# A change to a kernel

A Trainium2 kernel in raw Bass. Each change is traced through the code before it is run; then its result is given, and at the end why.

## The inputs

From the reference program:

~~~python
kernel_name = 'mk_seq_preln_d1_jaxref_r4_85541d'
_drawn_inputs = setup_inputs
def setup_inputs(seed: int=0):
    np.random.seed(seed)
    _w = jnp.asarray
    def _L0_attn_setup():
        import jax, jax.numpy as jnp
        import numpy as np
        B, T, D, H = (64, 128, 256, 256)
        key = jax.random.key(seed)
        k1, k2, k3 = jax.random.split(key, 3)
        scale = 0.02
        return {'x': jax.random.normal(k1, (B, T, D), dtype=jnp.float32), 'Wi': jax.random.normal(k2, (H, D), dtype=jnp.float32) * scale, 'bi': jnp.zeros((H,), dtype=jnp.float32), 'Wh': jax.random.normal(k3, (H, H), dtype=jnp.float32) * scale, 'bh': jnp.zeros((H,), dtype=jnp.float32)}
    _L0_attn_in = _L0_attn_setup()
    def _L0_ffn_setup():
        import jax, jax.numpy as jnp
        import numpy as np
        B, T, D = (4, 512, 256)
        H, DH, E, SEL = (8, 64, 5, 2)
        def _topk_mask(logits, k):
            _, idx = jax.lax.top_k(logits, k)
            return jnp.sum(jax.nn.one_hot(idx, logits.shape[-1], dtype=logits.dtype), axis=-2)
        key = jax.random.key(seed)
        ks = jax.random.split(key, 7)
        s = 0.02
        x = jax.random.normal(ks[0], (B, T, D), dtype=jnp.float32)
        Wq = jax.random.normal(ks[1], (D, H * DH), dtype=jnp.float32) * s
        Wk = jax.random.normal(ks[2], (D, H * DH), dtype=jnp.float32) * s
        Ws = jax.random.normal(ks[3], (D, H * E), dtype=jnp.float32) * s
        Wd = jax.random.normal(ks[4], (D, H * E), dtype=jnp.float32) * s
        Wv = jax.random.normal(ks[5], (E, D, DH), dtype=jnp.float32) * s
        Wo = jax.random.normal(ks[6], (E, DH, D), dtype=jnp.float32) * s
        return {'x': x, 'Wq': Wq, 'Wk': Wk, 'Ws': Ws, 'Wd': Wd, 'Wv': Wv, 'Wo': Wo}
    _L0_ffn_in = _L0_ffn_setup()
    _d = {'L0_attn_x': _L0_attn_in['x'], 'L0_attn_Wi': _L0_attn_in['Wi'], 'L0_attn_bi': _L0_attn_in['bi'], 'L0_attn_Wh': _L0_attn_in['Wh'], 'L0_attn_bh': _L0_attn_in['bh'], 'L0_ffn_Wq': _L0_ffn_in['Wq'], 'L0_ffn_Wk': _L0_ffn_in['Wk'], 'L0_ffn_Ws': _L0_ffn_in['Ws'], 'L0_ffn_Wd': _L0_ffn_in['Wd'], 'L0_ffn_Wv': _L0_ffn_in['Wv'], 'L0_ffn_Wo': _L0_ffn_in['Wo']}
    _x0 = _d['L0_attn_x']
    _d['L0_attn_x'] = jax.random.normal(jax.random.fold_in(jax.random.key(seed), 1), (2, 2048, 256), dtype=_x0.dtype)
    del _x0
    return _d
def setup_inputs(seed=0):
    import zlib
    import numpy as np
    out = dict(_drawn_inputs(seed))
    spreads = {'L0_attn_bi': (0.0, 0.1), 'L0_attn_bh': (0.0, 0.1)}
    factors = {'L0_ffn_Wq': 8.0,
     'L0_ffn_Wk': 8.0,
     'L0_ffn_Ws': 7.448,
     'L0_ffn_Wd': 5.795,
     'L0_ffn_Wv': 2.752,
     'L0_ffn_Wo': 2.773}
    for name, (base, spread) in spreads.items():
        noise = np.random.default_rng([zlib.crc32(name.encode()), seed]).standard_normal(out[name].shape)
        drawn = base * np.exp(spread * noise) if base else spread * noise
        out[name] = jnp.asarray(drawn.astype(out[name].dtype))
    for name, factor in factors.items():
        out[name] = (out[name] * factor).astype(out[name].dtype)
    return out
~~~

## The kernel

This version passes the check below. Parts that the changes do not touch are left out, as marked.

~~~python
from contextlib import ExitStack
import concourse.bass as bass
from concourse import mybir
F32 = mybir.dt.float32
F32R = mybir.dt.float32r
I32 = mybir.dt.int32
ALU = mybir.AluOpType
ACT = mybir.ActivationFunctionType
AX = mybir.AxisListType
P = 128
B, T, D = 2, 2048, 256
DC = D // P
H, DH, E, SEL = 8, 64, 5, 2
EPS = 1e-5
C = P // B
L = T // C
WARM = 16
TOLERANCE = 2.0 ** -21
JT = T // P
XV = E * DH
GL = 2 * H * E
PAIRS = H // 2
def build(nc, x, wi_t, wh_t, bi, bh, wq, wk, w_tok, wo, out):
    dram = {
        name: nc.dram_tensor(name, shape, F32, kind="Internal").ap()
# ... lines 26 to 31 left out
    with ExitStack() as ctx:
        ident = ctx.enter_context(nc.sbuf_tensor("ident", [P, P], F32))
        gates = ctx.enter_context(nc.sbuf_tensor("gates", [P, B * JT, 2 * H, E], F32))
        prepare(nc, dram, x, wi_t, wh_t, bi, bh, w_tok, ident, gates)
        attend(nc, dram, wq, wk, wo, ident, gates, out)
def rsqrt(v, link, y, var, tmp, tmp_bits, var_bits, y_bits):
    link(v.tensor_scalar(tmp_bits, var_bits, 1, None, ALU.logical_shift_right))
    link(v.tensor_scalar(y_bits, tmp_bits, -1.0, float(0x5F3759DF), ALU.mult, ALU.add))
    for _ in range(3):
        link(v.tensor_tensor(tmp, y, y, ALU.mult))
        link(v.tensor_tensor(tmp, tmp, var, ALU.mult))
        link(v.tensor_scalar(tmp, tmp, -0.5, 1.5, ALU.mult, ALU.add))
        link(v.tensor_tensor(y, y, tmp, ALU.mult))
def prepare(nc, dram, x, wi_t, wh_t, bi, bh, w_tok, ident, gates):
    with ExitStack() as ctx:
        def sb(name, shape, dt=F32):
            return ctx.enter_context(nc.sbuf_tensor(name, shape, dt))
        def psum(name):
            return ctx.enter_context(nc.psum_tensor(name, [P, 512], F32))
        def sem(name):
            return ctx.enter_context(nc.semaphore(name))
# ... lines 53 to 91 left out
        G = L // 4
        GROUPS = [2, 3, 0, 1]
        GJ = G // 2
        ROUTED = [(0, GJ), (GJ, 2 * GJ), (2 * GJ, 3 * GJ), (3 * GJ, JT - 1), (JT - 1, JT)]
        PARTS = [(0, G // 2), (G // 2, G), (G, 2 * G), (2 * G, 3 * G), (3 * G, L)]
        PAIR_ORDER = [j for g in GROUPS for j in range(g * G // 2, (g + 1) * G // 2)]
        count = [0]
        def logit_of(t):
            return logit[:, (t % B) * JT + t // B].rearrange("p g e -> p (g e)")
        def counted(ins):
            count[0] += 1
            ins.then_inc(dve, 1)
        def link(ins):
            counted(ins)
            nc.vector.wait_ge(dve, count[0])
# ... lines 107 to 119 left out
        with nc.Block() as block:
# ... lines 121 to 149 left out
            def _(pool):
                nc.gpsimd.memset(ident[:], 0.0).then_inc(ident_zero, 1)
                pool.wait_ge(ident_zero, 1)
                nc.gpsimd.affine_select(out=ident[:], in_=ident[:], compare_op=ALU.not_equal, fill=1.0,
                                        base=0, pattern=[[-1, P]], channel_multiplier=1).then_inc(ident_ok, 1)
                for e in range(E):
                    nc.gpsimd.memset(rank[:, :, :, e], float(e)).then_inc(ranks_zero, 1)
                for n, (lo, hi) in enumerate(PARTS):
                    pool.wait_ge(norm2_known, n + 1)
                    for s in range(lo, hi):
                        nc.gpsimd.tensor_scalar(xn[:, s, :], x_sb[:, s, :], mean[:, s:s + 1], rstd[:, s:s + 1],
                                                ALU.subtract, ALU.mult).then_inc(norm2, 1)
# ... lines 162 to 182 left out
                def start_states(steps):
                    dve_eng.wait_ge(h_ready, 2 * steps)
                    for k in range(DC):
                        last = v.tensor_copy(
                            h_t[:, k, 0, :].rearrange("p (b c) -> p b c", b=B)[:, :, 1:C],
                            h_t[:, k, L, :].rearrange("p (b c) -> p b c", b=B)[:, :, 0:C - 1])
                        last.then_inc(started, 1)
# ... lines 190 to 243 left out
                def transpose_pair(n, j, normed, done):
                    for s2 in range(2):
                        for k in range(DC):
                            last = nc.tensor.transpose(
                                normed[n % 2][:, (2 * k + s2) * P:(2 * k + s2 + 1) * P],
                                xn[:, 2 * j + s2, k * P:(k + 1) * P], ident[:])
                    last.then_inc(done, 1)
                def transposes1(lo, hi):
                    for n in range(lo, hi):
                        pe.wait_ge(norm1, 2 * n + 2)
                        if n >= 2 and n - 2 < 2 * GJ:
                            pe.wait_ge(tp1_act, n - 1)
                        elif n >= 2 and n % 2 == 0:
                            pe.wait_ge(tp1_act, 2 * GJ + (n - 2 * GJ) // 2)
                        elif n >= 2:
                            pe.wait_ge(tp1_dve, (n - 2 * GJ) // 2)
                        transpose_pair(n, PAIR_ORDER[n], tp, tp1)
                def x_part(q, s, alone=False):
                    for m in range(DC):
                        for k in range(DC):
                            last = nc.tensor.matmul(z[q % 2][m][:, 0:P], wi_sb[:, k, m * P:(m + 1) * P],
                                                    xn_t[:, k, s, :], start=(k == 0),
                                                    stop=alone and k == DC - 1)
                        if alone:
                            last.then_inc(z_ready, 1)
                def h_part(parity, steps, slot):
                    for k in range(DC):
                        pe.wait_ge(h_ready, steps * 2 - 1 + k)
                        for m in range(DC):
                            last = nc.tensor.matmul(z[parity][m][:, 0:P], wh_sb[:, k, m * P:(m + 1) * P],
                                                    h_t[:, k, slot, :], start=False, stop=(k == DC - 1))
                            if k == DC - 1:
                                last.then_inc(z_ready, 1)
                def sweep(steps):
                    with pe.Fori(0, L // 2 - 1) as i:
                        h_part(0, i * 2 + steps, i * 2)
                        x_part(1, i * 2 + 1)
                        h_part(1, i * 2 + (steps + 1), i * 2 + 1)
                        x_part(0, i * 2 + 2)
                    h_part(0, steps + (L - 2), L - 2)
                    x_part(1, L - 1)
                    h_part(1, steps + (L - 1), L - 1)
# ... lines 286 to 321 left out
                def back_to_rows(s):
                    if s >= 2:
                        pe.wait_ge(added, s - 1)
                    for k in range(DC):
                        last = nc.tensor.transpose(tp[s % 2][:, k * P:(k + 1) * P], h_t[:, k, s + 1, :],
                                                   ident[:])
                    last.then_inc(back, 1)
                def token_products(j):
                    pe.wait_ge(tp2_out, 2 * (j + 1))
                    for b in range(B):
                        t = 2 * j + b
                        if t >= 4:
                            pe.wait_ge(tok_out, 3 * (t - 3))
                        for k in range(DC):
                            last = nc.tensor.matmul(z[j % 2][b][:, 0:XV + GL], x2_t[:, k, b, j * P:(j + 1) * P],
                                                    w_tok_sb[:, k, :], start=(k == 0), stop=(k == DC - 1))
                        last.then_inc(tok, 1)
# ... lines 339 to 353 left out
            def _(act):
                def transposed1(n):
                    act.wait_ge(tp1, n + 1)
                    nc.scalar.activation(xn_t[:, :, 2 * PAIR_ORDER[n]:2 * PAIR_ORDER[n] + 2, :],
                                         tp[n % 2][:].rearrange("p (k s n) -> p k s n", k=DC, s=2),
                                         ACT.Copy).then_inc(tp1_act, 1)
# ... lines 360 to 362 left out
                def step(parity, steps, slot):
                    for m in range(DC):
                        act.wait_ge(z_ready, steps * 2 + m + 1)
                        nc.scalar.activation(h_t[:, m, slot, :], z[parity][m][:, 0:P], ACT.Tanh,
                                             bias=bias[:, m:m + 1]).then_inc(h_ready, 1)
# ... lines 368 to 388 left out
                for j in range(JT + 1):
                    if j < JT:
                        act.wait_ge(tp2, j + 1)
                        for k in range(DC):
                            nc.scalar.activation(
                                x2_t[:, k, :, j * P:(j + 1) * P].rearrange("p b (s c) -> p b s c", s=2),
                                tk[j % 2][:, 2 * k * P:2 * (k + 1) * P].rearrange("p (s b c) -> p b s c", s=2, b=B),
                                ACT.Copy).then_inc(tp2_out, 1)
                    for b in range(B if j else 0):
                        t = 2 * (j - 1) + b
                        products = z[(j - 1) % 2][b]
                        act.wait_ge(tok, t + 1)
                        nc.scalar.activation(weight[:, b * JT + j - 1, :], products[:, XV:XV + H * E], ACT.Exp,
                                             scale=-1.0).then_inc(tok_out, 1)
                        nc.scalar.activation(logit_of(t), products[:, XV:XV + GL], ACT.Copy).then_inc(tok_out, 1)
                        if t >= 2:
                            act.wait_ge(xv_stored[t % 2], 16 * (t // 2))
                        nc.scalar.activation(tok_sb[:, t % 2, :], products[:, 0:XV], ACT.Copy
                                             ).then_inc(tok_out, 1)
SCALE = DH ** -0.5
CH = 512
NCH = T // CH
ROWS = 2 * JT
UNITS = JT // 2
PBUF = 3
LAG_T = 2
LAG_AV = 6
AV_STEPS = JT // 4
HEAD = LAG_AV
FIRST_SLOTS = range(0, HEAD)
OWN_SLOTS = range(HEAD, ROWS)
NEXT_SLOTS = range(ROWS, ROWS + HEAD)
DVE_UNITS = 3
QUERY_SLOT = {9: 0, 17: 1, 25: 2}
LAST_U = UNITS - 2
TURN = [("k", 0), ("e", 0), ("k", 1), ("e", 1), ("k", 2), ("k", 3),
        ("t", ROWS - 2, 0), ("av", 2, 0), ("t", ROWS - 2, 1), ("t", ROWS - 2, 2), ("av", 2, 1), ("t", ROWS - 2, 3),
        ("t", ROWS - 1, 0), ("av", 3, 0), ("t", ROWS - 1, 1), ("t", ROWS - 1, 2), ("av", 3, 1), ("t", ROWS - 1, 3),
        ("q", 3)]
AHEAD_OF_ALL = [*(("k", n) for n in range(NCH)), *(("q", n) for n in range(NCH))]
def transposes_in(slot):
    return None if slot < LAG_T or slot in (ROWS, ROWS + 1) else slot - LAG_T
def product_in(slot):
    if slot < HEAD or slot >= ROWS + 4:
        return None, None
    return (UNITS - 1, slot - ROWS) if slot >= ROWS else ((slot - HEAD) // 4, (slot - HEAD) % 4)
def output_in(slot):
    n = slot - LAG_AV - 4
    if slot == ROWS:
        return UNITS - 2
    if slot == ROWS + 4:
        return UNITS - 1
    return n // 4 if 0 <= n and slot < ROWS and n % 4 == 0 else None
def copier(t, g):
    two = t in (ROWS - 2, ROWS - 1) or product_in(t + LAG_T)[0] is None
    return "dve" if g == 1 or (g == 3 and two) else "act"
def buffer_of(r):
    return r % ROWS % PBUF
def former_row(r):
    return max(q for q in range(r) if buffer_of(q) == buffer_of(r))
class Ring:
    def __init__(self, slots, turn, before=None):
        self.use, self.act, self.dve = {}, {}, {}
        self.before = before.totals() if before else (0, 0, 0)
        for slot in slots:
# ... lines 454 to 467 left out
        self.key = {n: key for key, n in self.use.items()}
    def add(self, key, act, dve):
        self.use[key] = len(self.use)
        if act:
            self.act[key] = len(self.act)
        if dve:
            self.dve[key] = len(self.dve)
    def totals(self):
        return len(self.use), len(self.act), len(self.dve)
def attend(nc, dram, wq, wk, wo, ident, gates, out):
    AHEAD = Ring(FIRST_SLOTS, AHEAD_OF_ALL)
    BODY = Ring([*OWN_SLOTS, *NEXT_SLOTS], TURN, before=AHEAD)
    A_USE, A_ACT, A_DVE = AHEAD.totals()
    N_USE, N_ACT, N_DVE = BODY.totals()
    assert A_USE % 2 == 0 and N_USE % 2 == 0
    with ExitStack() as ctx:
        def sb(name, shape, dt=F32):
            return ctx.enter_context(nc.sbuf_tensor(name, shape, dt))
        def psum(name, n):
            return ctx.enter_context(nc.psum_tensor(name, [P, n], F32))
        def sem(name):
            return ctx.enter_context(nc.semaphore(name))
# ... lines 490 to 505 left out
        o_t = sb("o_t", [P, 2, 2 * P])
# ... lines 507 to 510 left out
        ring = [psum(f"ring{p}", CH) for p in range(2)]
        av = [psum(f"av{p}", CH) for p in range(2)]
# ... lines 513 to 516 left out
        used, act_out, dve_out = sem("used"), sem("act_out"), sem("dve_out")
        keys, keys_upper, keys_lower = sem("keys"), sem("keys_upper"), sem("keys_lower")
        k_in, q_in = [sem(f"k_in{c}") for c in range(NCH // 2)], [sem(f"q_in{c}") for c in range(NCH)]
        scored, s_out, exp_out = sem("scored"), sem("s_out"), sem("exp_out")
        av_done, av_out = sem("av_done"), sem("av_out")
# ... lines 522 to 526 left out
        def experts_first(n):
            flat = probs[:].rearrange("p a n -> p (a n)")
            return flat[:, 2 * n * XV:2 * (n + 1) * XV].rearrange("p (j e k) -> p j e k", j=2, e=E)
        x1_in, projected, finished, out_in = sem("x1_in"), sem("projected"), sem("finished"), sem("out_in")
        def weigh(e, n, link, experts, to, scratch):
            for h in range(2):
                g_w = gate_v[:, 2 * n:2 * n + 2, h, :].unsqueeze(3).to_broadcast([P, 2, E, DH])
                link(e.tensor_tensor(scratch, experts, g_w, ALU.mult))
                out_h = to[:, 2 * n:2 * n + 2, h, :]
                for k in range(1, E):
                    left = scratch[:, :, 0, :] if k == 1 else out_h
                    ins = e.tensor_tensor(out_h, left, scratch[:, :, k, :], ALU.add)
                    if h == 0 or k < E - 1:
                        link(ins)
            return ins
        def keys_bank(n):
            return s_ps[n // 2][:, (n % 2) * CH:(n % 2 + 1) * CH]
        class Counts:
            def __init__(self, eng, ring_no, b=None, hp=None):
                self.eng, self.ring, self.b = eng, ring_no, b
                self.p = None if b is None else b * PAIRS + hp
            def wait(self, semaphore, n, per_pair, per_seq=0, before=0):
                v = n + before
                if self.p is not None:
                    v = self.p * per_pair + v
                    if per_seq:
                        v = v + self.b * per_seq
                self.eng.wait_ge(semaphore, v)
            def of_turn(self, semaphore, n, each):
                self.wait(semaphore, n, each, 0, 0 if self.p is None else each)
            def used(self, key):
                self.wait(used, self.ring.use[key] + 1, N_USE, JT, self.ring.before[0])
            def act_copied(self, key):
                self.wait(act_out, self.ring.act[key] + 1, N_ACT, JT, self.ring.before[1])
            def dve_copied(self, key):
                self.wait(dve_out, self.ring.dve[key] + 1, N_DVE, 0, self.ring.before[2])
            def copied(self, key):
                if key in self.ring.dve:
                    self.dve_copied(key)
                else:
                    self.act_copied(key)
            def row_copied(self, t):
                self.act_copied(("t", t, 2 if copier(t, 3) == "dve" else 3))
                self.dve_copied(("t", t, 3 if copier(t, 3) == "dve" else 1))
        with nc.Block() as block:
            @block.sync
            def _(sp):
                def load_weights(head_pair):
                    for n, w in enumerate((wk, wq)):
                        sp.dma_start(w_pair[:, :, n, :],
                                     w.rearrange("(k p) n -> p k n", p=P)[:, :, bass.ds(head_pair * P, P)]
                                     ).then_inc(w_in, 16)
                def load_chunk(seq, c):
                    sp.dma_start(xc[:, c], dram["x2t_dram"][:, :, bass.ds(seq, 1), c * CH:(c + 1) * CH]
                                 .rearrange("p k o n -> p k (o n)")).then_inc(x_in[c], 16)
                def load_values(seq, n):
                    sp.dma_start(xv_c[:, n % 2],
                                 dram["xv_dram"][bass.ds(seq, 1), 2 * n:2 * n + 2]
                                 .rearrange("o j p (e k) -> p (o j) e k", e=E)).then_inc(xv_in[n % 2], 16)
                top, bottom = slice(0, DH), slice(DH, P)
                OTHER_HALVES = ((0, bottom, top), (1, top, bottom))
                def lower_queries(c, n):
                    c.dve_copied(("q", n))
                    cs = slice(n * CH, (n + 1) * CH)
                    for h, to, of in OTHER_HALVES:
                        sp.dma_start(q_s[to, h, cs].bitcast(F32), q_low[of, n % 2, :].bitcast(F32)
                                     ).then_inc(q_in[n], 16)
                def twice_keys(c, n):
                    c.of_turn(keys_lower, 2 * n + 2, NCH)
                    cs = slice(2 * n * CH, 2 * (n + 1) * CH)
                    for h, to, of in OTHER_HALVES:
                        sp.dma_start(k_s[to, :, h, cs].bitcast(F32), k_s[of, :, h, cs].bitcast(F32)
                                     ).then_inc(k_in[n], 16)
                load_weights(0)
                load_chunk(0, 0)
                for n in (0, DVE_UNITS, 1, 2, *range(DVE_UNITS + 1, UNITS)):
                    if n == 1:
                        load_chunk(0, 1)
                    sp.dma_start(experts_first(n), dram["xv_dram"][0, 2 * n:2 * n + 2]
                                 .rearrange("j p (e k) -> p j e k", e=E)).then_inc(xv_first[n], 16)
                for c in range(2, NCH):
                    load_chunk(0, c)
                sp.dma_start(wo_sb[:, 0:2, :], wo[0:2 * P].rearrange("(c p) d -> p c d", p=P)).then_inc(wo_in, 16)
                sp.dma_start(wo_sb[0:DH, 2, :], wo[2 * P:XV]).then_inc(wo_in, 16)
                c = Counts(sp, AHEAD)
                for n in range(NCH // 2):
                    twice_keys(c, n)
                for n in range(NCH):
                    lower_queries(c, n)
                with sp.Fori(0, B) as b:
                    with sp.Fori(0, PAIRS) as hp:
# ... lines 618 to 620 left out
                        for n in range(UNITS):
                            if n >= 2:
                                c.wait(v_mixed, n - 1, UNITS)
                            load_values(seq, n)
                            if n == 1:
                                load_weights(pair)
                                sp.wait_ge(out_in, b * (32 * JT) + 16)
                                for chunk in range(NCH):
                                    load_chunk(seq, chunk)
                            if n in (4, 6, 7):
                                lower_queries(c, {4: 0, 6: 1, 7: 2}[n])
                        for n in range(NCH // 2):
                            twice_keys(c, n)
                        lower_queries(c, NCH - 1)
                        c.wait(v_mixed, UNITS, UNITS)
                        c.wait(av_done, UNITS, UNITS)
                        sp.dma_start(v_sb[:], v_next[:]).then_inc(v_in, 16)
                    for n in range(2):
                        sp.dma_start(last[:, 8 * n:8 * n + 8, :],
                                     dram["x1_dram"][bass.ds(b, 1), n * T // 2:(n + 1) * T // 2]
                                     .rearrange("o (j p) d -> p (o j) d", p=P)).then_inc(x1_in, 16)
                    rows = out.rearrange("b (c s) d -> b s c d", s=L)[bass.ds(b, 1)]
                    for j in range(JT):
                        sp.wait_ge(finished, b * JT + (j + 1))
                        for s2 in range(2):
                            sp.dma_start(rows[0, 2 * j + s2], last[s2 * C:(s2 + 1) * C, j, :]).then_inc(out_in, 16)
                sp.wait_ge(out_in, 16 + 32 * JT * B)
            @block.gpsimd
            def _(pool):
                g = nc.gpsimd
                def mix(u, link):
                    for i in range(2):
                        j = 2 * u + i
                        link(g.tensor_tensor(mixed[:], o_rows[:, u % 2, i].unsqueeze(2).to_broadcast([P, 2, E, DH]),
                                             gate_o[:, j].unsqueeze(3).to_broadcast([P, 2, E, DH]), ALU.mult))
                        link(g.tensor_tensor(acc[:, j], acc[:, j], mixed[:, 0], ALU.add))
                        ins = g.tensor_tensor(acc[:, j], acc[:, j], mixed[:, 1], ALU.add)
                        if i == 0:
                            link(ins)
                    ins.then_inc(gated, 1)
                total = [0]
                def link0(ins):
                    total[0] += 1
                    ins.then_inc(pool_chain, 1)
                    pool.wait_ge(pool_chain, total[0])
# ... lines 666 to 678 left out
                LINKS = 2 + 9 * UNITS + 5 * UNITS
# ... lines 680 to 685 left out
                        def link(ins):
                            done[0] += 1
                            ins.then_inc(pool_chain, 1)
                            c.wait(pool_chain, done[0], LINKS, 0, before)
# ... lines 690 to 708 left out
            def _(eng):
                v = nc.vector
                def lower_keys(c, n):
                    c.of_turn(keys_upper, n + 1, NCH)
                    cs = slice(n * CH, (n + 1) * CH)
                    for h in range(2):
                        ps = slice(h * DH, (h + 1) * DH)
                        ins = v.tensor_tensor(k_s[ps, 1, h, cs], keys_bank(n)[ps, :], k_s[ps, 0, h, cs].bitcast(F32),
                                              ALU.subtract)
                    ins.then_inc(keys_lower, 1)
                def lower_queries(c, n):
                    c.act_copied(("q", n))
                    if n >= 2:
                        c.of_turn(q_in[n - 2], 32, 32)
                    elif c.p is not None:
                        c.of_turn(q_in[n - 2 + NCH], 0, 32)
                    cs = slice(n * CH, (n + 1) * CH)
                    for h in range(2):
                        ps = slice(h * DH, (h + 1) * DH)
                        ins = v.tensor_tensor(q_low[ps, n % 2, :], ring[c.ring.use["q", n] % 2][ps, :],
                                              q_s[ps, h, cs].bitcast(F32), ALU.subtract)
                    ins.then_inc(dve_out, 1)
                def scores_out(c, r, c2):
                    c.wait(scored, 2 * r + c2 + 1, 2 * ROWS)
                    if c2 == 0 and r >= PBUF and ("t", former_row(r), 3) in c.ring.use:
                        c.used(("t", former_row(r), 3))
                    if c2 == 1:
                        c.wait(s_out, 2 * r + 1, 2 * ROWS)
                    v.tensor_scalar(probs[:, buffer_of(r), c2 * T // 2:(c2 + 1) * T // 2], s_ps[c2][:],
                                    -SCALE, least[:, r % ROWS, 0:1] if c2 else None, ALU.mult, ALU.min,
                                    accum_out=least[:, r % ROWS, c2:c2 + 1]).then_inc(s_out, 1)
                def transposed_out(c, t, g):
                    c.used(("t", t, g))
                    u = t // 4
                    if u >= 2:
                        c.wait(av_done, u - 1, UNITS)
                    v.tensor_copy(probs_t[:, u % 2, 4 * g:4 * g + 4, t % 2, (t // 2 % 2) * P:(t // 2 % 2 + 1) * P],
                                  ring[c.ring.use["t", t, g] % 2][:].rearrange("p (j n) -> p j n", n=P)
                                  ).then_inc(dve_out, 1)
                def rows_out(c, u):
                    c.wait(exp_out, 4 * u + 4, ROWS)
                    v.tensor_tensor(inv[:], sums[:, 4 * u:4 * u + 4, 0], sums[:, 4 * u:4 * u + 4, 1],
                                    ALU.add).then_inc(dve, 1)
                    c.wait(dve, 2 * u + 1, 2 * UNITS)
                    v.reciprocal(inv[:], inv[:]).then_inc(dve, 1)
                    c.wait(dve, 2 * u + 2, 2 * UNITS)
                    c.used(("o", u))
                    c.wait(gated, u - 1, UNITS, 0, 2)
                    v.tensor_tensor(o_rows[:, u % 2].rearrange("p i h d -> p (i h) d"),
                                    ring[c.ring.use["o", u] % 2][:, 0:2 * P].rearrange("p (n d) -> p n d", d=DH),
                                    inv[:].unsqueeze(2).to_broadcast([P, 4, DH]), ALU.mult
                                    ).then_inc(dve_out, 1)
                def turn(c):
                    for op in TURN:
                        if op[0] == "k":
                            lower_keys(c, op[1])
                        elif op[0] == "q":
                            lower_queries(c, op[1])
                        elif op[0] == "t" and copier(*op[1:]) == "dve":
                            transposed_out(c, *op[1:])
                def one_slot(c, slot):
                    t = transposes_in(slot)
                    scores_out(c, slot, 0)
                    if t is not None:
                        transposed_out(c, t, 1)
                    scores_out(c, slot, 1)
                    if t is not None and copier(t, 3) == "dve":
                        transposed_out(c, t, 3)
                    if slot in QUERY_SLOT:
                        lower_queries(c, QUERY_SLOT[slot])
                    if output_in(slot) is not None:
                        rows_out(c, output_in(slot))
                made = [0]
                def link_first(ins):
                    made[0] += 1
                    ins.then_inc(dve_first, 1)
                    eng.wait_ge(dve_first, made[0])
                scratch = probs_t[:].rearrange("p u j h n -> p (u j h n)")[:, 0:2 * XV].rearrange(
                    "p (j e k) -> p j e k", j=2, e=E)
                eng.wait_ge(first_gates, 1)
                c = Counts(eng, AHEAD)
                for i, (what, n) in enumerate(AHEAD_OF_ALL):
                    if i % 2 == 1 and i // 2 < DVE_UNITS:
                        eng.wait_ge(xv_first[i // 2], 16)
                        weigh(v, i // 2, link_first, experts_first(i // 2), v_sb, scratch
                              ).then_inc(first_mixed_dve, 1)
                        eng.wait_ge(first_mixed_dve, i // 2 + 1)
                        if i // 2 == DVE_UNITS - 1:
                            eng.sem_inc(v_in, 8)
# ... lines 798 to 801 left out
                for slot in FIRST_SLOTS:
                    if slot < PBUF:
                        last_unit = min(UNITS - 1, ((slot + 1) * T - 1) // (2 * XV))
                        eng.wait_ge(first_mixed, last_unit + 1 - DVE_UNITS)
                    one_slot(c, slot)
                with eng.Fori(0, B) as b:
                    eng.wait_ge(used, b * (PAIRS * N_USE + JT) + A_USE)
                    v.memset(acc[:], 0.0).then_inc(acc_zero, 1)
                    with eng.Fori(0, PAIRS) as hp:
                        c = Counts(eng, BODY, b, hp)
                        for slot in OWN_SLOTS:
                            one_slot(c, slot)
                        turn(c)
                        for slot in NEXT_SLOTS:
                            one_slot(c, slot)
                    eng.wait_ge(x1_in, b * 32 + 32)
                    for j in range(JT):
                        eng.wait_ge(projected, b * JT + (j + 1))
                        v.tensor_tensor(last[:, j, :], av[j % 2][:, 0:D], last[:, j, :], ALU.add
                                        ).then_inc(finished, 1)
            @block.tensor
            def _(pe):
                mm = nc.tensor.matmul
                def project(c, n, is_query, bank):
                    c.of_turn(w_in, 32, 32)
                    c.of_turn(x_in[n], 16, 16)
                    for k in range(DC):
                        ins = mm(bank, w_pair[:, k, is_query, :], xc[:, n, k, :], start=(k == 0),
                                 stop=(k == DC - 1))
                    return ins
                def queries(c, n):
                    bank = bank_of(c, ("q", n))
                    project(c, n, 1, bank[:]).then_inc(used, 1)
                def project_keys(c, n):
                    if c.p is not None:
                        c.wait(s_out, 2 * (ROWS - 1) + n // 2 + 1, 2 * ROWS)
                    project(c, n, 0, keys_bank(n)).then_inc(keys, 1)
                def bank_of(c, key):
                    n = c.ring.use[key]
                    if n >= 2:
                        c.copied(c.ring.key[n - 2])
                    elif c.p is None:
                        pass
                    elif n == 0:
                        c.wait(act_out, 0, N_ACT, JT, A_ACT)
                        c.wait(dve_out, -1, N_DVE, 0, A_DVE)
                    else:
                        c.wait(dve_out, 0, N_DVE, 0, A_DVE)
                    return ring[n % 2]
                def scores(c, r, c2):
                    h, i = r % 2, r % ROWS // 2
                    pairs = 1 + r // ROWS
                    if r % 8 == 0 and c2 == 0:
                        c.wait(q_in[r % ROWS // 8], 32 * pairs, 32)
                    if r >= 1:
                        c.wait(s_out, 2 * (r - 1) + c2 + 1, 2 * ROWS)
# ... lines 858 to 865 left out
                def transposes(c, t, g):
                    to = bank_of(c, ("t", t, g))
                    c.wait(exp_out, t + 1, ROWS)
                    for n in range(4):
                        ins = nc.tensor.transpose(to[:, n * P:(n + 1) * P],
                                                  probs[:, buffer_of(t), (4 * g + n) * P:(4 * g + n + 1) * P],
                                                  ident[:])
                    ins.then_inc(used, 1)
                def product(c, u, part, half):
                    if part == 0 and half == 0:
                        if u == 0:
                            c.wait(act_out, 0, N_ACT, JT, A_ACT)
                            c.wait(dve_out, 0, N_DVE, 0, A_DVE)
                            c.wait(v_in, 16, 16)
                        else:
                            c.row_copied(4 * u + 3)
                        if u >= 2:
                            c.wait(av_out, u - 1, UNITS)
                    for j in range(part * AV_STEPS + half * 2, part * AV_STEPS + half * 2 + 2):
                        for h in range(2):
                            ins = mm(av[u % 2][h * DH:(h + 1) * DH, 0:2 * P], v_sb[:, j, h, :],
                                     probs_t[:, u % 2, j, h, :], start=(j == 0), stop=(j == JT - 1))
                    if part == 3 and half == 1:
                        ins.then_inc(av_done, 1)
                def output(c, u):
                    bank = bank_of(c, ("o", u))
                    c.wait(av_out, u + 1, UNITS)
                    for i in range(2):
                        ins = nc.tensor.transpose(bank[:, i * P:(i + 1) * P],
                                                  o_t[:, u % 2, i * P:(i + 1) * P], ident[:])
                    ins.then_inc(used, 1)
                def turn(c):
                    for op in TURN:
                        if op[0] == "k":
                            project_keys(c, op[1])
                        elif op[0] == "q":
                            queries(c, op[1])
                        elif op[0] == "t":
                            transposes(c, *op[1:])
                        elif op[0] == "av":
                            product(c, LAST_U, *op[1:])
                def one_slot(c, slot):
                    t = transposes_in(slot)
                    u, part = product_in(slot)
                    scores(c, slot, 0)
                    if t is not None:
                        transposes(c, t, 0)
                    if u is not None:
                        product(c, u, part, 0)
                    if t is not None:
                        transposes(c, t, 1)
                    scores(c, slot, 1)
                    if t is not None:
                        transposes(c, t, 2)
                    if u is not None:
                        product(c, u, part, 1)
                    if t is not None:
                        transposes(c, t, 3)
                    if slot in QUERY_SLOT:
                        queries(c, QUERY_SLOT[slot])
                    if output_in(slot) is not None:
                        output(c, output_in(slot))
# ... lines 928 to 934 left out
                    one_slot(c, slot)
                with pe.Fori(0, B) as b:
                    with pe.Fori(0, PAIRS) as hp:
                        c = Counts(pe, BODY, b, hp)
                        for slot in OWN_SLOTS:
                            one_slot(c, slot)
                        turn(c)
                        for slot in NEXT_SLOTS:
                            one_slot(c, slot)
                    pe.wait_ge(wo_in, 32)
                    pe.wait_ge(dve_out, b * (PAIRS * N_DVE) + (PAIRS * N_DVE + A_DVE))
                    pe.wait_ge(act_out, b * (PAIRS * N_ACT + JT) + (PAIRS * N_ACT + A_ACT))
                    for j in range(JT + 1):
                        if j < JT:
                            pe.wait_ge(gated, b * (PAIRS * UNITS) + ((PAIRS - 1) * UNITS + 2 + j // 2 + 1))
                            if j >= 2:
                                pe.wait_ge(act_out, b * (PAIRS * N_ACT + JT) + (PAIRS * N_ACT + A_ACT + j - 1))
                            a = acc[:, j].rearrange("p e d -> p (e d)")
                            for k in range(3):
                                w = P if k < 2 else DH
                                ins = nc.tensor.transpose(ring[j % 2][0:w, k * P:(k + 1) * P],
                                                          a[:, k * P:k * P + w], ident[:])
                            ins.then_inc(used, 1)
                        if j >= 1:
                            i = j - 1
                            pe.wait_ge(act_out, b * (PAIRS * N_ACT + JT) + (PAIRS * N_ACT + A_ACT + i + 1))
                            if i >= 2:
                                pe.wait_ge(finished, b * JT + (i - 1))
# ... lines 963 to 969 left out
            def _(act):
                a = nc.scalar.activation
                def upper_parts(to, n, src):
                    for h in range(2):
                        ps = slice(h * DH, (h + 1) * DH)
                        ins = a(to[ps, h, n * CH:(n + 1) * CH], src[ps, :], ACT.Copy)
                    return ins
                def upper_keys(c, n):
                    c.of_turn(keys, n + 1, NCH)
                    upper_parts(k_s[:, 0], n, keys_bank(n)).then_inc(keys_upper, 1)
                def upper_queries(c, n):
                    c.used(("q", n))
                    upper_parts(q_s, n, ring[c.ring.use["q", n] % 2]).then_inc(act_out, 1)
                def exponentials(c, r, half):
                    if half == 0:
                        c.wait(s_out, 2 * r + 2, 2 * ROWS)
                    x = probs[:, buffer_of(r), half * T // 2:(half + 1) * T // 2]
                    ins = a(x, x, ACT.Exp, bias=least[:, r % ROWS, 1:2], scale=-1.0,
                            accum_out=sums[:, r % ROWS, half:half + 1])
                    if half:
                        ins.then_inc(exp_out, 1)
                def transposed_out(c, t, g):
                    c.used(("t", t, g))
                    u = t // 4
                    if u >= 2:
                        c.wait(av_done, u - 1, UNITS)
                    a(probs_t[:, u % 2, 4 * g:4 * g + 4, t % 2, (t // 2 % 2) * P:(t // 2 % 2 + 1) * P],
                      ring[c.ring.use["t", t, g] % 2][:].rearrange("p (j n) -> p j n", n=P), ACT.Copy
                      ).then_inc(act_out, 1)
                def turn(c):
                    for op in TURN:
                        if op[0] == "e":
                            exponentials(c, ROWS - 1, op[1])
                        elif op[0] == "k":
                            upper_keys(c, op[1])
                        elif op[0] == "q":
                            upper_queries(c, op[1])
                        elif op[0] == "t" and copier(*op[1:]) == "act":
                            transposed_out(c, *op[1:])
                def one_slot(c, slot):
                    r, t = slot - 1, transposes_in(slot)
                    new_row = slot not in (0, ROWS)
                    if new_row:
                        exponentials(c, r, 0)
                    if t is not None:
                        transposed_out(c, t, 0)
                    if new_row:
                        exponentials(c, r, 1)
                    if output_in(slot) is not None:
                        u = output_in(slot)
                        c.wait(av_done, u + 1, UNITS)
                        if u >= 2:
                            c.used(("o", u - 2))
                        a(o_t[:, u % 2, :], av[u % 2][:, 0:2 * P], ACT.Copy).then_inc(av_out, 1)
                    if t is not None:
                        transposed_out(c, t, 2)
                        if copier(t, 3) == "act":
                            transposed_out(c, t, 3)
                    if slot in QUERY_SLOT:
                        upper_queries(c, QUERY_SLOT[slot])
# ... lines 1030 to 1036 left out
                    one_slot(c, slot)
                with act.Fori(0, B) as b:
                    with act.Fori(0, PAIRS) as hp:
                        c = Counts(act, BODY, b, hp)
                        for slot in OWN_SLOTS:
                            one_slot(c, slot)
                        turn(c)
                        for slot in NEXT_SLOTS:
                            one_slot(c, slot)
                    for n in (NCH - 2, NCH - 1):
                        act.wait_ge(q_in[n], b * (32 * PAIRS) + 32 * (PAIRS + 1))
                    for j in range(JT):
                        act.wait_ge(used, b * (PAIRS * N_USE + JT) + (PAIRS * N_USE + A_USE + j + 1))
                        if j >= 2:
                            act.wait_ge(projected, b * JT + (j - 1))
                        a(acc_t[:, j % 2, 0:2, :], ring[j % 2][:, 0:2 * P].rearrange("p (c n) -> p c n", c=2), ACT.Copy)
                        a(acc_t[0:DH, j % 2, 2, :], ring[j % 2][0:DH, 2 * P:3 * P], ACT.Copy).then_inc(act_out, 1)
_INS = ["x", "wi_t", "wh_t", "bi", "bh", "wq", "wk", "w_tok", "wo"]
def kernel(L0_attn_x, L0_attn_Wi, L0_attn_bi, L0_attn_Wh, L0_attn_bh, L0_ffn_Wq, L0_ffn_Wk, L0_ffn_Ws,
# ... lines 1056 to 1073 left out
    args = [nc.dram_tensor(k, arrays[k].shape, mybir.dt.from_np(arrays[k].dtype), kind="ExternalInput").ap()
            for k in _INS]
    out = nc.dram_tensor("out", [B, T, D], F32, kind="ExternalOutput").ap()
# ... lines 1077 to 1080 left out
~~~

## The check

Each version is built for the chip and then run in the instruction-level simulator with its race detector on. The run must end, and the outputs must be finite and agree with the reference within bounds. A version can fail by a data race, a semaphore race, a deadlock, NaN or inf, wrong values, a read of memory that it has not written, or a refusal by the build. The simulator fills memory that was never written with NaN and refuses most reads of bytes that still belong to an earlier tile. The race detector takes semaphore waits and drains, with what follows from them, as order. Queue order serves between TensorE's matmuls and transposes, except in the row-tile case below; on another engine it does not order a compute instruction's write after an earlier compute instruction's read, whatever the distance. It also counts as data races, when nothing orders them, two engines on one PSUM bank and 32-partition quadrant, reads included; two matmuls from different row tiles of one tiling mode into one bank and quadrant; and two Pool instructions in which different Q7 cores both read or both write the same 16 partitions, the cores being counted from each operand's start partition. A wait on an engine's compute instruction covers its earlier compute instructions. Most reads of SBUF or PSUM bytes last written under another tensor's name are refused, padding included.

## Change 1, to the kernel above

~~~diff
--- before.py
+++ after.py
@@ -425,6 +425,8 @@
         ("t", ROWS - 2, 0), ("av", 2, 0), ("t", ROWS - 2, 1), ("t", ROWS - 2, 2), ("av", 2, 1), ("t", ROWS - 2, 3),
         ("t", ROWS - 1, 0), ("av", 3, 0), ("t", ROWS - 1, 1), ("t", ROWS - 1, 2), ("av", 3, 1), ("t", ROWS - 1, 3),
         ("q", 3)]
+LAST_TURN = [op for op in TURN if op[0] not in ("k", "q")]
+NO_QUERIES, NO_ROWS = [("q", 3)], [[("t", ROWS + n, g) for n in rows for g in range(4)] for rows in ((0, 1, 2), (3,))]
 AHEAD_OF_ALL = [*(("k", n) for n in range(NCH)), *(("q", n) for n in range(NCH))]
 def transposes_in(slot):
     return None if slot < LAG_T or slot in (ROWS, ROWS + 1) else slot - LAG_T
@@ -554,6 +556,13 @@
                 self.eng.wait_ge(semaphore, v)
             def of_turn(self, semaphore, n, each):
                 self.wait(semaphore, n, each, 0, 0 if self.p is None else each)
+            def goes_on(self):
+                return self.p < B * PAIRS - 1
+            def ends(self):
+                return self.p == B * PAIRS - 1
+            def passed(self, semaphore, keys):
+                numbers = {id(used): self.ring.use, id(act_out): self.ring.act, id(dve_out): self.ring.dve}
+                self.eng.sem_inc(semaphore, len([k for k in keys if k in numbers[id(semaphore)]]))
             def used(self, key):
                 self.wait(used, self.ring.use[key] + 1, N_USE, JT, self.ring.before[0])
             def act_copied(self, key):
@@ -629,9 +638,10 @@
                                     load_chunk(seq, chunk)
                             if n in (4, 6, 7):
                                 lower_queries(c, {4: 0, 6: 1, 7: 2}[n])
-                        for n in range(NCH // 2):
-                            twice_keys(c, n)
-                        lower_queries(c, NCH - 1)
+                        with sp.If(c.goes_on()):
+                            for n in range(NCH // 2):
+                                twice_keys(c, n)
+                            lower_queries(c, NCH - 1)
                         c.wait(v_mixed, UNITS, UNITS)
                         c.wait(av_done, UNITS, UNITS)
                         sp.dma_start(v_sb[:], v_next[:]).then_inc(v_in, 16)
@@ -758,8 +768,8 @@
                                     ring[c.ring.use["o", u] % 2][:, 0:2 * P].rearrange("p (n d) -> p n d", d=DH),
                                     inv[:].unsqueeze(2).to_broadcast([P, 4, DH]), ALU.mult
                                     ).then_inc(dve_out, 1)
-                def turn(c):
-                    for op in TURN:
+                def turn(c, ops):
+                    for op in ops:
                         if op[0] == "k":
                             lower_keys(c, op[1])
                         elif op[0] == "q":
@@ -811,9 +821,17 @@
                         c = Counts(eng, BODY, b, hp)
                         for slot in OWN_SLOTS:
                             one_slot(c, slot)
-                        turn(c)
-                        for slot in NEXT_SLOTS:
-                            one_slot(c, slot)
+                        with eng.If(c.goes_on()):
+                            turn(c, TURN)
+                            for slot in NEXT_SLOTS:
+                                one_slot(c, slot)
+                        with eng.If(c.ends()):
+                            turn(c, LAST_TURN)
+                            c.passed(dve_out, NO_QUERIES)
+                            rows_out(c, UNITS - 2)
+                            c.passed(dve_out, NO_ROWS[0])
+                            rows_out(c, UNITS - 1)
+                            c.passed(dve_out, NO_ROWS[1])
                     eng.wait_ge(x1_in, b * 32 + 32)
                     for j in range(JT):
                         eng.wait_ge(projected, b * JT + (j + 1))
@@ -894,8 +912,8 @@
                         ins = nc.tensor.transpose(bank[:, i * P:(i + 1) * P],
                                                   o_t[:, u % 2, i * P:(i + 1) * P], ident[:])
                     ins.then_inc(used, 1)
-                def turn(c):
-                    for op in TURN:
+                def turn(c, ops):
+                    for op in ops:
                         if op[0] == "k":
                             project_keys(c, op[1])
                         elif op[0] == "q":
@@ -938,9 +956,22 @@
                         c = Counts(pe, BODY, b, hp)
                         for slot in OWN_SLOTS:
                             one_slot(c, slot)
-                        turn(c)
-                        for slot in NEXT_SLOTS:
-                            one_slot(c, slot)
+                        with pe.If(c.goes_on()):
+                            turn(c, TURN)
+                            for slot in NEXT_SLOTS:
+                                one_slot(c, slot)
+                        with pe.If(c.ends()):
+                            turn(c, LAST_TURN)
+                            c.passed(used, NO_QUERIES)
+                            product(c, UNITS - 1, 0, 0)
+                            output(c, UNITS - 2)
+                            for part in range(4):
+                                for half in range(2):
+                                    if (part, half) != (0, 0):
+                                        product(c, UNITS - 1, part, half)
+                            c.passed(used, NO_ROWS[0])
+                            output(c, UNITS - 1)
+                            c.passed(used, NO_ROWS[1])
                     pe.wait_ge(wo_in, 32)
                     pe.wait_ge(dve_out, b * (PAIRS * N_DVE) + (PAIRS * N_DVE + A_DVE))
                     pe.wait_ge(act_out, b * (PAIRS * N_ACT + JT) + (PAIRS * N_ACT + A_ACT))
@@ -996,8 +1027,13 @@
                     a(probs_t[:, u % 2, 4 * g:4 * g + 4, t % 2, (t // 2 % 2) * P:(t // 2 % 2 + 1) * P],
                       ring[c.ring.use["t", t, g] % 2][:].rearrange("p (j n) -> p j n", n=P), ACT.Copy
                       ).then_inc(act_out, 1)
-                def turn(c):
-                    for op in TURN:
+                def output_out(c, u):
+                    c.wait(av_done, u + 1, UNITS)
+                    if u >= 2:
+                        c.used(("o", u - 2))
+                    a(o_t[:, u % 2, :], av[u % 2][:, 0:2 * P], ACT.Copy).then_inc(av_out, 1)
+                def turn(c, ops):
+                    for op in ops:
                         if op[0] == "e":
                             exponentials(c, ROWS - 1, op[1])
                         elif op[0] == "k":
@@ -1016,11 +1052,7 @@
                     if new_row:
                         exponentials(c, r, 1)
                     if output_in(slot) is not None:
-                        u = output_in(slot)
-                        c.wait(av_done, u + 1, UNITS)
-                        if u >= 2:
-                            c.used(("o", u - 2))
-                        a(o_t[:, u % 2, :], av[u % 2][:, 0:2 * P], ACT.Copy).then_inc(av_out, 1)
+                        output_out(c, output_in(slot))
                     if t is not None:
                         transposed_out(c, t, 2)
                         if copier(t, 3) == "act":
@@ -1040,11 +1072,19 @@
                         c = Counts(act, BODY, b, hp)
                         for slot in OWN_SLOTS:
                             one_slot(c, slot)
-                        turn(c)
-                        for slot in NEXT_SLOTS:
-                            one_slot(c, slot)
+                        with act.If(c.goes_on()):
+                            turn(c, TURN)
+                            for slot in NEXT_SLOTS:
+                                one_slot(c, slot)
+                        with act.If(c.ends()):
+                            turn(c, LAST_TURN)
+                            c.passed(act_out, NO_QUERIES)
+                            output_out(c, UNITS - 2)
+                            c.passed(act_out, NO_ROWS[0])
+                            output_out(c, UNITS - 1)
+                            c.passed(act_out, NO_ROWS[1])
                     for n in (NCH - 2, NCH - 1):
-                        act.wait_ge(q_in[n], b * (32 * PAIRS) + 32 * (PAIRS + 1))
+                        act.wait_ge(q_in[n], b * (32 * PAIRS - (32 if n == NCH - 1 else 0)) + 32 * (PAIRS + 1))
                     for j in range(JT):
                         act.wait_ge(used, b * (PAIRS * N_USE + JT) + (PAIRS * N_USE + A_USE + j + 1))
                         if j >= 2:
~~~

### Trace

1. Hunks in order.
 - `LAST_TURN` drops the "k" and "q" ops. `NO_QUERIES` and `NO_ROWS` list skipped ring keys.
 - `Counts` gains `goes_on`, `ends` and `passed`, the last a bare `sem_inc` on `used`, `act_out` or `dve_out`.
 - SP: `twice_keys` and `lower_queries(c, 3)` go under `If(goes_on)` (`k_in`, `q_in[3]`).
 - DVE: `turn` takes `ops`. The last pair runs `LAST_TURN`, two `rows_out` and three `passed(dve_out)`.
 - PE: the same form, with the unit 7 products, two `output` calls and three `passed(used)`.
 - ACT: `output_out` is factored out. The last pair runs it twice, with three `passed(act_out)`. The final `q_in` wait is altered.

2. Branch cover. `B * PAIRS` is 8, so p runs 0..7. p = 0 and p = 3 take `goes_on`, and p = 7 takes `ends`. All four engines compute the same p from `b` and `hp`, and on DVE, PE and ACT exactly one branch runs per pair. How `If` compares an expression in registers is builder behaviour that no printed line shows.

3. Does the altered `q_in` wait still have its increments? `q_in[3]` gets 32 ahead, then 32 in each of pairs 0..6: 256 in all. ACT at b = 0 waits for 0 + 160 (ahead plus four pairs). At b = 1 it waits for 96 + 160 = 256, which is met exactly. `q_in[2]` keeps 32 + 8 * 32 = 288, and its wait is 128 + 160 = 288. The counts agree.

4. Do the skipped keys match the ring's order? `transposes_in(34..37)` gives t = 32..35, and slots 32 and 33 give none. `output_in(32)` is 6 and `output_in(36)` is 7. PE's `one_slot` runs `output` after its slot's transposes, so the order is q3, o6, rows 32 to 34, o7, row 35. `NO_ROWS` holds (0, 1, 2) and (3,), which agrees. `Ring.__init__` is partly left out, but `use` is what PE's order must follow.
 Amounts: PE passes 1, 12 and 4. For rows 32 to 35, is `copier(t, 3)` on DVE? `product_in(34)` and `product_in(35)` give a unit, so rows 32 and 33 put g = 3 on ACT. `product_in(36)` is `None`, so rows 34 and 35 put it on DVE. `passed` filters through the ring's own dictionaries, so totals stay right.

5. Can the last pair deadlock? PE: product(7,0,0) needs `row_copied(31)`, from copies in `LAST_TURN`, and `av_out` for unit 5. `output(6)` needs ACT's `output_out(6)`, which needs `av_done` of unit 6, raised by the "av" ops still in `LAST_TURN`. `output(7)` needs `output_out(7)`, which waits on the eighth unit and on `used(("o", 5))`, both earlier. `rows_out(7)` needs 32 exponentials, the last from the "e" ops. In `output(7)`, `bank_of` waits on the key two back, row 34 g = 2, which ACT supplies through `passed(act_out, NO_ROWS[0])` after `output_out(6)`. No cycle appears.

6. Buffers: unit 7 uses `av[1]` and `probs_t[:, 1]`. Its `u >= 2` wait on `av_out` stays inside `product`. `o_t[:, 0]` is rewritten by unit 6 after `used(("o", 4))`. `o_rows` keeps its `gated` wait. The skipped `project_keys` leaves `s_ps` untouched afterwards. These accesses keep their named waits, provided those waits mean what they meant before.

7. Do they? Consider PE's end. `LAST_TURN` closes with `("t", 31, 3)`, whose final transpose does `ins.then_inc(used, 1)`. The next line is `c.passed(used, NO_QUERIES)`, a `sem_inc(used, 1)`. With N as the count that `used(("t", 31, 3))` asks for, g = 2's increment leaves N - 1, and two increments can then raise it to N: the transpose's, on completion, and the bare one. Is anything between them? No `wait_ge` on PE follows the transpose, and no drain.
 The Trainium skill's PSUM page says a sequencer-only semaphore instruction waits for earlier work to be dispatched, not finished, so its increment can fire while a matmul is in flight. The bare one can therefore come first and let DVE copy a bank still being written.

8. Is it closed by some other wait that DVE makes? DVE's `transposed_out(c, 31, 3)` does `c.used(...)` and then waits `av_done` for unit 6, with u = 7. That reads u - 1 = 6, meaning unit 5 done, which says nothing about this transpose. It stays open.

9. The same question on DVE: `turn(c, LAST_TURN)` ends with the `tensor_copy` of (31, 3) and `.then_inc(dve_out, 1)`, followed directly by `c.passed(dve_out, NO_QUERIES)`. PE's `row_copied(31)` wants exactly the copy's count and can be met by the bare increment. On ACT the copy of (31, 2) is followed by `passed(act_out, NO_QUERIES)`, with the same result.

10. Later ones: `output(7)` raises `used` by one on its last transpose, and `passed(used, NO_ROWS[1])` adds 4 at once. `rows_out(7)` on DVE waits `used(("o", 7))`, which the 4 alone can exceed. `rows_out(7)` itself is followed by `passed(dve_out, NO_ROWS[1])`, and PE's totals wait before projection can be met without it.

11. Contrast with a bare increment the kernel already had: `eng.sem_inc(v_in, 8)` stands after `eng.wait_ge(first_mixed_dve, i // 2 + 1)`, so DVE's own work is known finished before it. None of the nine new `passed` calls has such a wait on its engine's preceding instruction.

12. Operands: every new engine call reuses an existing helper with the same tensors, so no new legality or unwritten read arises. The skipped keys and queries have no reader after p = 7.

13. Weighing: counts, bank order and progress hold. The expected fault is that waits on `used`, `dve_out` and `act_out` in the last pair can be met by a bare increment in place of the instruction's own. This is on every schedule in the sense of missing order, first at the end of `LAST_TURN`. Data races on the ring banks and `probs_t` would follow from it, so a semaphore race is the likelier first report. The remaining doubt is whether the simulator counts a sequencer increment as behind the engine's earlier work.

Verdict before the run: it fails with a semaphore race (chance of passing: 27 in 100).

### Result

The version failed with a semaphore race.

~~~text
SemaphoreRace: PE (I-7925) increments semaphore 138:used from 1137 to 1138 and is not ordered after Activation (I-9261)'s wait for it >= 1136, which can be met by PE (I-7912) (incremented it to 1136) and also by this update: on hardware the wait may pass after either.
~~~

## Trying a fix

Step 7: I-7925 is likely PE's `passed(used, NO_QUERIES)`, 1137 to 1138; ACT's 1136 fits `used(("t", 31, 2))`. Each `passed` needs a wait for its engine's earlier increments. In the last pair SP also skips the waits of `twice_keys` and `lower_queries(c, 3)`, which stood behind chunk 3's load; `last` likely overlays that chunk, so SP now waits `x_in[3]`.

~~~diff
--- before.py
+++ after.py
@@ -562,6 +562,11 @@
                 return self.p == B * PAIRS - 1
             def passed(self, semaphore, keys):
-                numbers = {id(used): self.ring.use, id(act_out): self.ring.act, id(dve_out): self.ring.dve}
-                self.eng.sem_inc(semaphore, len([k for k in keys if k in numbers[id(semaphore)]]))
+                numbers, per_pair, per_seq, before = {
+                    id(used): (self.ring.use, N_USE, JT, self.ring.before[0]),
+                    id(act_out): (self.ring.act, N_ACT, JT, self.ring.before[1]),
+                    id(dve_out): (self.ring.dve, N_DVE, 0, self.ring.before[2])}[id(semaphore)]
+                skipped = [k for k in keys if k in numbers]
+                self.wait(semaphore, numbers[skipped[0]], per_pair, per_seq, before)
+                self.eng.sem_inc(semaphore, len(skipped))
             def used(self, key):
                 self.wait(used, self.ring.use[key] + 1, N_USE, JT, self.ring.before[0])
@@ -643,4 +648,5 @@
                                 twice_keys(c, n)
                             lower_queries(c, NCH - 1)
+                        c.of_turn(x_in[NCH - 1], 16, 16)
                         c.wait(v_mixed, UNITS, UNITS)
                         c.wait(av_done, UNITS, UNITS)
~~~

Each bare increment now follows a wait for exactly the count before its first skipped key, so it is ordered after every increment that other engines' waits counted. On DVE the wait also orders the reuse of `inv` between the two `rows_out` calls. The SP wait asks 144 in the last pair, which nine loads supply. The risk is a left-out line whose order rested on the skipped turn, or a ring order different from the assumed one, which would deadlock. Chance of passing: 77 in 100.

The patched version passed the check.

The run confirms that a wait before each bare increment clears the report. It cures the fault, though the patched version was not run on a chip. The SP wait on `x_in[3]` guesses that `last` overlays `xc`, from left-out lines. It may be more order than needed.

## Why change 1 failed

The rule is the Trainium skill's PSUM page's: a sequencer instruction waits for earlier work to be dispatched, not completed. Before the change, the skipped counts came from the instructions' own `then_inc`, such as q3's last matmul on PE. By that page a chip could be harmed: Activation could read a ring bank that PE is still writing, a PSUM collision or wrong data. Not run.

The trace in hindsight. Step 7 decided it: a bare increment right after an in-flight transpose. It picked DVE's wait for `("t", 31, 3)`; the message names Activation's for `("t", 31, 2)`, one count lower, which the same increment can also meet.

Step 8 is false at "waits `av_done` for unit 6": with u = 7 the value 6 means units 0 to 5 done, as its next sentence says.

Step 10 is false at "PE's totals wait before projection can be met without it": for b = 1 that wait asks for 8 * N_DVE + A_DVE, every `dve_out` increment there is, the one in `rows_out(7)` included.

The result settles step 13's doubt: the simulator does not take the bare increment as following the engine's earlier work. Step 2's `If` behaviour and step 4's ring order rested on what is not printed; the patched version, whose new waits use that order's numbers, passed.

To carry over. Where an engine raises a semaphore by a bare increment, check for each wait that it could help to meet too early that it is ordered, by a wait or a drain, after the increments which that wait counts, or else after that wait itself.
